# A change to a kernel

A Trainium2 kernel in Tile for eight cores. Each change is traced through the code before it is run; then its result is given, and at the end why.

## The reference

~~~python
import numpy as np
import jax
import jax.numpy as jnp
def _softmax(x, axis=-1):
    return jax.nn.softmax(x, axis=axis)
def _gelu(x):
    return jax.nn.gelu(x, approximate=True)
def _silu(x):
    return jax.nn.silu(x)
def _sigmoid(x):
    return jax.nn.sigmoid(x)
def _layernorm(x, axis=-1, eps=1e-05):
    m = jnp.mean(x, axis=axis, keepdims=True)
    v = jnp.var(x, axis=axis, keepdims=True)
    return (x - m) / jnp.sqrt(v + eps)
def _scatter_add(tgt, idx, src, axis=0):
    return tgt.at[idx].add(src)
def _segment_sum(src, seg, n):
    return jax.ops.segment_sum(src, seg, n)
kernel_name = 'mk_adaln_d1_jaxref_r4_faec64'
def setup_float32(seed: int=0):
    np.random.seed(seed)
    _w = jnp.asarray
    def _L0_attn_setup():
        import jax, jax.numpy as jnp
        import numpy as np
        Q_H, KV_H, DIM = (32, 8, 1024)
        HEAD_DIM = DIM // Q_H
        FACTOR = Q_H // KV_H
        BS, SL = (2, 512)
        key = jax.random.key(0)
        ks = jax.random.split(key, 9)
        s_in = 1.0 / np.sqrt(DIM)
        x = jax.random.normal(ks[0], (BS, SL, DIM), dtype=jnp.float32)
        wq_w = jax.random.uniform(ks[1], (DIM, Q_H * HEAD_DIM), jnp.float32, -s_in, s_in)
        wq_b = jax.random.uniform(ks[2], (Q_H * HEAD_DIM,), jnp.float32, -s_in, s_in)
        wk_w = jax.random.uniform(ks[3], (DIM, KV_H * HEAD_DIM), jnp.float32, -s_in, s_in)
        wk_b = jax.random.uniform(ks[4], (KV_H * HEAD_DIM,), jnp.float32, -s_in, s_in)
        wv_w = jax.random.uniform(ks[5], (DIM, KV_H * HEAD_DIM), jnp.float32, -s_in, s_in)
        wv_b = jax.random.uniform(ks[6], (KV_H * HEAD_DIM,), jnp.float32, -s_in, s_in)
        wo_w = jax.random.uniform(ks[7], (DIM, DIM), jnp.float32, -s_in, s_in)
        wo_b = jax.random.uniform(ks[8], (DIM,), jnp.float32, -s_in, s_in)
        return {'x': x, 'wq_w': wq_w, 'wq_b': wq_b, 'wk_w': wk_w, 'wk_b': wk_b, 'wv_w': wv_w, 'wv_b': wv_b, 'wo_w': wo_w, 'wo_b': wo_b}
    _L0_attn_in = _L0_attn_setup()
    def _L0_ffn_setup():
        import jax, jax.numpy as jnp
        import numpy as np
        LORA_SCALE = 16.0 / jnp.sqrt(16.0)
        TOP_K = 2
        key = jax.random.key(0)
        k1, k2, k3, k4 = jax.random.split(key, 4)
        B_, S, D, O, E, R = (4, 512, 1024, 1024, 4, 16)
        x = jax.random.normal(k1, (B_, S, D), dtype=jnp.float32)
        router_w = jax.random.normal(k2, (E, D), dtype=jnp.float32) * 0.02
        A = jax.random.normal(k3, (E, R, D), dtype=jnp.float32) * 0.02
        B = jax.random.normal(k4, (O,), dtype=jnp.float32)
        B = jax.random.normal(k4, (E, O, R), dtype=jnp.float32) * 0.02
        return {'x': x, 'router_w': router_w, 'A': A, 'B': B}
    _L0_ffn_in = _L0_ffn_setup()
    _L0_c = _w((lambda *s: np.random.randn(*s).astype(np.float32) * 0.05)(4, 1024))
    _L0_wmod = _w((lambda *s: np.random.randn(*s).astype(np.float32) * 0.05)(1024, 6 * 1024) * 1024 ** (-0.5))
    _d = {'L0_attn_x': _L0_attn_in['x'], 'L0_attn_wq_w': _L0_attn_in['wq_w'], 'L0_attn_wq_b': _L0_attn_in['wq_b'], 'L0_attn_wk_w': _L0_attn_in['wk_w'], 'L0_attn_wk_b': _L0_attn_in['wk_b'], 'L0_attn_wv_w': _L0_attn_in['wv_w'], 'L0_attn_wv_b': _L0_attn_in['wv_b'], 'L0_attn_wo_w': _L0_attn_in['wo_w'], 'L0_attn_wo_b': _L0_attn_in['wo_b'], 'L0_ffn_router_w': _L0_ffn_in['router_w'], 'L0_ffn_A': _L0_ffn_in['A'], 'L0_ffn_B': _L0_ffn_in['B'], 'L0_c': _L0_c, 'L0_wmod': _L0_wmod}
    _x0 = _d['L0_attn_x']
    _d['L0_attn_x'] = jax.random.normal(jax.random.fold_in(jax.random.key(0), 1), (4, 1024, 1024), dtype=_x0.dtype)
    del _x0
    return _d
def reference_float32(L0_attn_x, L0_attn_wq_w, L0_attn_wq_b, L0_attn_wk_w, L0_attn_wk_b, L0_attn_wv_w, L0_attn_wv_b, L0_attn_wo_w, L0_attn_wo_b, L0_ffn_router_w, L0_ffn_A, L0_ffn_B, L0_c, L0_wmod):
    def _L0_attn_ref(x, wq_w, wq_b, wk_w, wk_b, wv_w, wv_b, wo_w, wo_b):
        import jax, jax.numpy as jnp
        import numpy as np
        Q_H, KV_H, DIM = (32, 8, 1024)
        HEAD_DIM = DIM // Q_H
        FACTOR = Q_H // KV_H
        BS, SL = (2, 512)
        bs, sl, _ = x.shape
        q = (x @ wq_w + wq_b).reshape(bs, sl, Q_H, HEAD_DIM)
        k = (x @ wk_w + wk_b).reshape(bs, sl, KV_H, HEAD_DIM)
        v = (x @ wv_w + wv_b).reshape(bs, sl, KV_H, HEAD_DIM)
        qg = q.reshape(bs, sl, KV_H, FACTOR, HEAD_DIM)
        scale = 1.0 / jnp.sqrt(jnp.asarray(HEAD_DIM, x.dtype))
        attn = jnp.einsum('bqhfd,bkhd->bhfqk', qg, k) * scale
        att = jax.nn.softmax(attn, axis=-1)
        a = jnp.einsum('bhfqk,bkhd->bqhfd', att, v)
        a = a.reshape(bs, sl, DIM)
        return a @ wo_w + wo_b
    def _L0_ffn_ref(x, router_w, A, B):
        import jax, jax.numpy as jnp
        import numpy as np
        LORA_SCALE = 16.0 / jnp.sqrt(16.0)
        TOP_K = 2
        D = x.shape[-1]
        flat = x.reshape(-1, D)
        logits = flat @ router_w.T
        topk_vals, topk_idx = jax.lax.top_k(logits, TOP_K)
        sparse = jnp.full_like(logits, -jnp.inf)
        rows = jnp.arange(logits.shape[0])[:, None]
        sparse = sparse.at[rows, topk_idx].set(topk_vals)
        gates = jax.nn.softmax(sparse, axis=-1)
        mid = jnp.einsum('tf,erf->ter', flat, A)
        all_deltas = jnp.einsum('ter,eor->teo', mid, B) * LORA_SCALE
        delta = jnp.einsum('te,teo->to', gates, all_deltas)
        return delta.reshape(*x.shape[:-1], -1)
    x = L0_attn_x
    mod = (_silu(L0_c) @ L0_wmod).reshape(L0_c.shape[0], 6, 1, -1)
    sa, ca, ga, sb, cb, gb = (mod[:, 0], mod[:, 1], mod[:, 2], mod[:, 3], mod[:, 4], mod[:, 5])
    ga = (2 * (ga >= 0) - 1) * jnp.maximum(jnp.abs(ga), 0.25)
    gb = (2 * (gb >= 0) - 1) * jnp.maximum(jnp.abs(gb), 0.25)
    h = _layernorm(x, axis=-1) * (1 + ca) + sa
    x = x + ga * _L0_attn_ref(h, L0_attn_wq_w, L0_attn_wq_b, L0_attn_wk_w, L0_attn_wk_b, L0_attn_wv_w, L0_attn_wv_b, L0_attn_wo_w, L0_attn_wo_b)
    h = _layernorm(x, axis=-1) * (1 + cb) + sb
    x = x + gb * _L0_ffn_ref(h, L0_ffn_router_w, L0_ffn_A, L0_ffn_B)
    return x
_drawn_inputs = setup_float32
def setup_float32(seed=0):
    import zlib
    import numpy as np
    out = dict(_drawn_inputs(seed))
    spreads = {}
    factors = {'L0_attn_wq_w': 8.0,
     'L0_attn_wq_b': 8.0,
     'L0_attn_wk_w': 8.0,
     'L0_attn_wk_b': 64.0,
     'L0_attn_wv_w': 8.0,
     'L0_attn_wv_b': 8.0,
     'L0_attn_wo_w': 8.0,
     'L0_attn_wo_b': 64.0,
     'L0_ffn_router_w': 8.0,
     'L0_ffn_A': 7.579,
     'L0_ffn_B': 7.582}
    for name, (base, spread) in spreads.items():
        noise = np.random.default_rng([zlib.crc32(name.encode()), seed]).standard_normal(out[name].shape)
        drawn = base * np.exp(spread * noise) if base else spread * noise
        out[name] = jnp.asarray(drawn.astype(out[name].dtype))
    for name, factor in factors.items():
        out[name] = (out[name] * factor).astype(out[name].dtype)
    return out
def setup_inputs():
    return {k: jnp.asarray(v).astype(jnp.bfloat16) for k, v in setup_float32(0).items()}
def reference(**inputs):
    out = reference_float32(**{k: v.astype(jnp.float32) for k, v in inputs.items()})
    return jax.tree.map(lambda v: v.astype(jnp.bfloat16), out)
~~~

## The kernel

This version passes the check below.

~~~python
import contextlib
import math
import numpy as np
import concourse.bass as bass
import concourse.tile as tile
from concourse import mybir
from concourse.libnrt import PhysicalAddress, get_dma_mask_from_physical, logical_to_physical_core_id
F32 = mybir.dt.float32
F16 = mybir.dt.float16
BF16 = mybir.dt.bfloat16
ALU = mybir.AluOpType
AF = mybir.ActivationFunctionType
AX = mybir.AxisListType
PSUM = bass.MemoryType.PSUM
EXP_SHIFT = -85.0
SAFE = (2.5e-34, 1e30)
CHUNKS = [(0, 1), (2,), (3,)]
UNITS = 3
IN_ORDER = (mybir.EngineType.PE, mybir.EngineType.Activation, mybir.EngineType.DVE)
PARTS = [[(0, 4), (4, 8)]] * 3 + [[(0, 4), (4, 7), (7, 8)]]
ENGINES_SAME, ENGINES_CROSS = 16, 8
SYNC_DEP = mybir.DependencyInfo(mybir.DependencyClass.Sync, mybir.DependencyReason.DATA)
def input_shard_spec():
    return {"L0_attn_x": (("core_a", "core_b"), "hbm", None)}
def _peer(arm, rank):
    phys = logical_to_physical_core_id(arm.logical - arm.logical % 8 + rank, arm.node_id_4)
    me = int(arm) % 128
    pa = PhysicalAddress.from_phys(phys, node_id=arm.node_id_4)
    mask = get_dma_mask_from_physical(me, phys)
    return {"pid": pa.pnc, "routing_id": pa.rid, "dma_engine_mask": mask}, bin(mask).count("1")
LARGE, SMALL, NONE = range(3)
class Jobs:
    def __init__(self):
        self.queue, self.now, self.held, self.closed = [], 0, None, False
    def add(self, name, gen, *behind, kind=LARGE):
        self.queue.append([name, gen, 0, kind, behind])
    def ready(self, *kinds):
        return next((j for j in self.queue if j[3] in kinds and self.may_run(j)), None)
    def may_run(self, job):
        return job[2] <= self.now and not any(k[0] in job[4] for k in self.queue)
    def advance(self, job):
        try:
            size, wait, held, job[3] = next(job[1])
        except StopIteration:
            size, wait, held = 0.0, 0, False
            self.queue.remove(job)
        job[2] = self.now + wait
        if held:
            self.held = job
        elif self.held is job:
            self.held = None
        return size
    def first_slot(self, credit):
        self.now += 1
        self.closed = False
        while credit > 0:
            job = self.held or self.ready(LARGE, SMALL)
            if job is None:
                return
            size = self.advance(job)
            credit -= size
            self.closed = size > 0 and self.held is None
            if self.closed:
                return
    def second_slot(self):
        if self.held is None and not self.closed and (job := self.ready(SMALL)):
            self.advance(job)
        seen = []
        while job := next((j for j in self.queue if j[3] == NONE and j not in seen), None):
            seen.append(job)
            while job in self.queue and job[3] == NONE and self.may_run(job):
                self.advance(job)
    def finish(self, name):
        while any(j[0] == name for j in self.queue):
            self.advance(self.held or next(j for j in self.queue if j[0] == name))
    def drain(self):
        while self.queue:
            self.now += 1
            for job in list(self.queue):
                if job in self.queue and self.may_run(job):
                    self.advance(job)
                    while self.held:
                        self.advance(job)
def kernel(tc, ins, outs):
    nc = tc.nc
    x, wmod, cin = ins["L0_attn_x"], ins["L0_wmod"], ins["L0_c"]
    wq, wk, wv, wo = (ins["L0_attn_w%s_w" % k] for k in "qkvo")
    bq, bk, bv, bo = (ins["L0_attn_w%s_b" % k] for k in "qkvo")
    router, A, B = ins["L0_ffn_router_w"], ins["L0_ffn_A"], ins["L0_ffn_B"]
    out = outs[0][:, :, :].rearrange("b s d -> (b s) d")
    groups = [list(range(8))]
    pool_only = [mybir.EngineType.Pool]
    pid = nc.partition_id()
    batch = pid // 2
    def after(inst, *earlier):
        for e in earlier:
            tc.add_manual_dep(inst.ins, e.ins.name, SYNC_DEP, reason="keeps the DMA queues free for the exchange")
    with (
        tc.sbuf_pool(name="cst", bufs=1) as cst,
        tc.sbuf_pool(name="wrk", bufs=3) as wrk,
        tc.sbuf_pool(name="ppool", bufs=8) as ppool,
        tc.tile_pool(name="psO", bufs=1, space=PSUM) as psO,
        tc.tile_pool(name="psM", bufs=1, space=PSUM) as psM,
        tc.tile_pool(name="dram", bufs=1, space=bass.MemoryType.DRAM) as dram,
        contextlib.ExitStack() as stack,
    ):
        early_cm = tc.tile_pool(name="psE", bufs=6, space=PSUM)
        psE = early_cm.__enter__()
        nc.scalar.preload_act_table_set("natural_log_exp_and_others")
        csb = cst.tile([32, 128], BF16, name="csb")
        nc.sync.dma_start(csb[:], cin[:, :].rearrange("b (c p) -> (b c) p", p=128))
        ident_d = nc.inline_tensor(np.eye(128, dtype=np.float32))
        identf = cst.tile([128, 128], F32, name="identf")
        nc.scalar.dma_start(identf[:], ident_d[:])
        xs = cst.tile([128, 4, 1024], BF16, name="xs")
        xrows = x[0].rearrange("(t p) d -> p t d", p=128)
        wmA = cst.tile([128, 8, 256], BF16, name="wmA")
        wmB = cst.tile([128, 8, 512], BF16, name="wmB")
        wmv = wmod[:, :].rearrange("(c p) n -> p c n", p=128)
        for t in range(2):
            nc.sync.dma_start(xs[:, t], xrows[:, t])
        nc.sync.dma_start(wmA[:], wmv[:, :, bass.ds(pid * 256, 256)])
        for t in range(2, 4):
            nc.sync.dma_start(xs[:, t], xrows[:, t])
        wks = cst.tile([128, 8, 256], BF16, name="wks")
        nc.sync.dma_start(wks[:], wk[:, :].rearrange("(c p) n -> p c n", p=128))
        brow = cst.tile([10, 128], BF16, name="brow")
        for i in range(2):
            nc.gpsimd.dma_start(
                brow[4 * i : 4 * i + 4, :].rearrange("g (j d) -> g j d", j=4),
                bq[512 * i : 512 * i + 512].rearrange("(j f d) -> f j d", j=4, f=4),
            )
        nc.gpsimd.dma_start(brow[8:10, :], bk[:].rearrange("(g p) -> g p", p=128))
        bvb = cst.tile([128, 256], BF16, name="bvb")
        nc.gpsimd.dma_start(bvb[:], bv[:].unsqueeze(0).to_broadcast([128, 256]))
        mallA = cst.tile([128, 8, 8], F32, name="mallA")
        mallB = cst.tile([128, 8, 16], F32, name="mallB")
        KT = [cst.tile([128, 2, 512], F16, name="KT%d" % k) for k in range(2)]
        V = [[cst.tile([128, 4, 4, 33], F16, name="V%d%d" % (k, i)) for i in range(2)] for k in range(2)]
        land = dram.tile([3, 8, 128, 1024], BF16, name="land")
        again = dram.tile([4, 8, 128, 1024], BF16, name="again")
        counts = cst.tile([128, 8, 1], F32, name="counts")
        last = cst.tile([128, 2, 8, 512], BF16, name="last")
        cc = stack.enter_context(tc.collective(
            replica_groups=groups, sems=13,
            shared_outs=[mallA[:], mallB[:], KT[1][:], V[1][0][:], V[1][1][:], land[:], last[:], again[:], counts[:]],
        ))
        s_mod, s_k, s_v, s_y = cc.sems[0:2], cc.sems[2:4], cc.sems[4:6], cc.sems[6:11]
        s_count, s_again = cc.sems[11:13]
        stack.enter_context(tc.manual_schedule(engines=set(IN_ORDER)))
        epsv = cst.tile([128, 1], F32, name="epsv")
        nc.vector.memset(epsv[:], 1e-5)
        sil = cst.tile([32, 128], F32, name="sil")
        nc.vector.tensor_scalar(sil[:], csb[:], -80.0, -1.0, ALU.max, ALU.mult)
        nc.scalar.activation(sil[:], sil[:], AF.Exp)
        nc.scalar.activation(sil[:], sil[:], AF.Ln, bias=1.0)
        nc.scalar.activation(sil[:], sil[:], AF.Exp, scale=-1.0)
        ident = cst.tile([128, 128], F16, name="ident")
        nc.vector.tensor_copy(ident[:], identf[:])
        identb = cst.tile([128, 128], BF16, name="identb")
        nc.vector.tensor_copy(identb[:], identf[:])
        silh = cst.tile([32, 128], F16, name="silh")
        nc.vector.tensor_mul(silh[:], sil[:], csb[:])
        tp = psM.tile([128, 32], F16, tag="m", name="tp")
        nc.tensor.transpose(tp[:], silh[:], ident[0:32, 0:32])
        silT = cst.tile([128, 4, 8], F16, name="silT")
        modA = cst.tile([128, 16], F32, name="modA")
        modB = cst.tile([128, 32], F32, name="modB")
        def modulation(wm, nb, mall, sem, mod):
            mps = psM.tile([128, nb, 4], F32, tag="m", name="mps")
            for c in range(8):
                for j in range(nb):
                    nc.tensor.matmul(
                        mps[:, j, :], wm[:, c, j * 128 : (j + 1) * 128], silT[:, :, c],
                        start=(c == 0 and j == 0), stop=(c == 7 and j == nb - 1),
                    )
            yield
            mloc = cst.tile([128, nb * 4], F32, name="mloc%d" % nb)
            evacs["mod%d" % nb] = nc.vector.tensor_copy(mloc[:], mps[:].rearrange("p j b -> p (j b)"))
            inc = cc.remote_dma_broadcast_einops(mall[:], mloc[:], remote_sem=sem, repeat="R p f -> S p R f")
            cc.wait_inc(sem, inc, acquire=[mall[:]])
            yield
            nc.vector.tensor_copy(
                mod[:], mall[:].rearrange("p r (j b) -> p (r j) b", b=4)[:, :, bass.ds(batch, 1)].rearrange("p n b -> p (n b)")
            )
            yield
        evacs = {}
        sa, ca = modA[:, 0:8], modA[:, 8:16]
        ga, sb, cb, gb = (modB[:, 8 * v : 8 * v + 8] for v in range(4))
        first_mod = modulation(wmA, 2, mallA, s_mod[0], modA)
        hT = [cst.tile([128, 512], F16, name="hT%d" % c) for c in range(8)]
        xh = cst.tile([128, 4, 1024], F16, name="xh", tag="xh_osb")
        tps = [psE.tile([128, 2, 512], F16, tag="e", name="tps%d" % k) for k in range(4)]
        warm = psO.tile([128, 512], F32, tag="o", name="warm")
        stats = [cst.tile([128, 12], F32, name="st%d" % t) for t in range(4)]
        mvs = [cst.tile([128, 4], F32, name="mv%d" % t) for t in range(4)]
        def ln_stats(t):
            nc.vector.bn_stats(stats[t][:, 0:6], xs[:, t, 0:512])
            nc.vector.bn_stats(stats[t][:, 6:12], xs[:, t, 512:1024])
            nc.vector.bn_aggr(mvs[t][:, 0:2], stats[t][:])
            nc.scalar.activation(mvs[t][:, 2:3], mvs[t][:, 1:2], AF.Ln, bias=epsv[:])
            nc.scalar.activation(mvs[t][:, 2:3], mvs[t][:, 2:3], AF.Exp, scale=-0.5)
        def ln_apply(t, on_act):
            mean, rstd, nmr = mvs[t][:, 0:1], mvs[t][:, 2:3], mvs[t][:, 3:4]
            if on_act:
                nc.vector.scalar_tensor_tensor(nmr, mean, -1.0, rstd, ALU.mult, ALU.mult)
                nc.scalar.activation(xh[:, t], xs[:, t], AF.Identity, bias=nmr, scale=rstd)
            else:
                nc.vector.tensor_scalar(xh[:, t], xs[:, t], mean, rstd, ALU.subtract, ALU.mult)
        def turn(t):
            for c in range(8):
                nc.tensor.transpose(tps[c // 2][:, c % 2, t * 128 : (t + 1) * 128], xh[:, t, c * 128 : (c + 1) * 128], ident[:])
        def warm_up(t, n):
            for k in range(n):
                nc.tensor.matmul(warm[:], identb[:], xs[:, t, 0:512], start=True, stop=True)
        bps = psM.tile([128, 10], BF16, tag="m", name="bps")
        bcol = cst.tile([128, 10], F32, name="bcol")
        ln_stats(0)
        nc.vector.tensor_copy(silT[:].rearrange("p b c -> p (b c)"), tp[:])
        warm_up(0, 5)
        ln_stats(1)
        ln_apply(0, True)
        next(first_mod)
        next(first_mod)
        ln_apply(1, True)
        turn(0)
        ln_stats(2)
        turn(1)
        ln_stats(3)
        ln_apply(2, False)
        warm_up(1, 1)
        nc.tensor.transpose(bps[:], brow[:], identb[0:10, 0:10])
        nc.vector.tensor_copy(bcol[:], bps[:])
        turn(2)
        next(first_mod)
        nc.vector.tensor_scalar_add(ca, ca, 1.0)
        ln_apply(3, False)
        turn(3)
        for c in (0, 2, 1, 3, 4, 6, 5, 7):
            src = tps[c // 2][:, c % 2]
            if c // 2 % 2 == 0:
                nc.vector.tensor_scalar(hT[c][:], src, ca[:, c : c + 1], sa[:, c : c + 1], ALU.mult, ALU.add)
            else:
                nc.scalar.activation(hT[c][:], src, AF.Identity, bias=sa[:, c : c + 1], scale=ca[:, c : c + 1])
        wqs = cst.tile([128, 8, 1024], BF16, name="wqs")
        wqv = wq[:, :].rearrange("(c p) n -> p c n", p=128)
        wvs = cst.tile([128, 8, 256], BF16, name="wvs")
        after(nc.sync.dma_start(wqs[:, :, 0:512], wqv[:, :, 0:512]), evacs["mod2"])
        after(nc.sync.dma_start(wvs[:], wv[:, :].rearrange("(c p) n -> p c n", p=128)), evacs["mod2"])
        for i in range(2):
            nc.gpsimd.memset(V[0][i][:, :, :, 32:33], 1.0)
        QT = cst.tile([128, 8, 512], F16, name="QT")
        wqg = wqs[:].rearrange("p c (i j f d) -> p c i f j d", i=2, j=4, f=4)
        def send_pair(dst, src, sem):
            for arm in tc.SwitchCoreId(pool_only):
                to, n = _peer(arm, (arm.logical % 8) ^ 1)
                assert n == ENGINES_SAME
                cc.remote_dma(dst, src, remote_sem=sem, **to)
            cc.wait_inc(sem, ENGINES_SAME, acquire=[dst])
        def k_proj(i, pool, tag, split=(1, 3, 5)):
            ps = pool.tile([128, 512], F32, tag=tag, name="kps")
            for n, c in enumerate((0, 2, 1, 3, 4, 6, 5, 7)):
                nc.tensor.matmul(ps[:], wks[:, c, i * 128 : (i + 1) * 128], hT[c][:], start=(n == 0), stop=(n == 7))
                if n in split:
                    yield 2.0, 0, True, LARGE
            if i == 0:
                for h in range(2):
                    nc.scalar.activation(KT[0][:, 0, 256 * h : 256 * h + 256], ps[:, 256 * h : 256 * h + 256], AF.Identity, bias=bcol[:, 8:9])
            else:
                nc.vector.tensor_scalar_add(KT[0][:, 1], ps[:], bcol[:, 9:10])
            send_pair(KT[1][:, i], KT[0][:, i], s_k[i])
            yield 2.0, 0, False, NONE
        ordered = {}
        def q_order(g):
            wqp = wrk.tile([128, 8, 128], BF16, name="wqp", tag="wqp", bufs=2)
            nc.vector.tensor_copy(wqp[:].rearrange("p c (j d) -> p c j d", d=32), wqg[:, :, g // 4, g % 4])
            return wqp
        def q_proj(g, pool, tag, split=(1, 3, 5)):
            wqp = ordered.pop(g) if g in ordered else q_order(g)
            ps = pool.tile([128, 512], F32, tag=tag, name="qps")
            for c in range(8):
                nc.tensor.matmul(ps[:], wqp[:, c], hT[c][:], start=(c == 0), stop=(c == 7))
                if c in split:
                    yield 2.0, 0, True, LARGE
            halves = (0, 256, 512) if g == 0 else (0, 512)
            for lo, hi in zip(halves, halves[1:]):
                nc.vector.tensor_scalar_add(QT[:, g, lo:hi], ps[:, lo:hi], bcol[:, g : g + 1])
            yield 2.0, 0, False, NONE
            if g < 7:
                ordered[g + 1] = q_order(g + 1)
            yield 0.0, 0, False, NONE
        def v_proj(i, pool, tag):
            ps = pool.tile([128, 4, 4, 32], F32, tag=tag, name="vps")
            for t in range(4):
                for c in range(8):
                    nc.tensor.matmul(
                        ps[:, t].rearrange("p j d -> p (j d)"), hT[c][:, t * 128 : (t + 1) * 128], wvs[:, c, i * 128 : (i + 1) * 128],
                        start=(c == 0), stop=(c == 7),
                    )
                if t < 3:
                    yield 3.0 if i == 0 and t == 1 else 2.0 if i else 1.5, 0, True, LARGE
            evacs["v%d" % i] = nc.vector.tensor_add(
                V[0][i][:, :, :, 0:32], ps[:],
                bvb[:, i * 128 : (i + 1) * 128].rearrange("p (j d) -> p j d", d=32).unsqueeze(1).to_broadcast([128, 4, 4, 32]),
            )
            send_pair(V[1][i][:], V[0][i][:], s_v[i])
            yield 2.0, 0, False, NONE
        ordered[0] = q_order(0)
        for gen in (k_proj(0, psE, "e"), q_proj(0, psE, "e")):
            for _ in gen:
                pass
        early_cm.__exit__(None, None, None)
        score_cm = tc.tile_pool(name="psS", bufs=2, space=PSUM, reuse_waits="tile")
        psS = score_cm.__enter__()
        wos = cst.tile([128, 8, 1024], BF16, name="wos")
        arows = cst.tile([68, 1024], BF16, name="arows")
        bsb = cst.tile([128, 8, 4, 16], BF16, name="bsb")
        bob = cst.tile([128, 1024], BF16, name="bob")
        def middle_loads():
            after(nc.sync.dma_start(wqs[:, :, 512:1024], wqv[:, :, 512:1024]), evacs["v0"])
            after(nc.sync.dma_start(wmB[:], wmv[:, :, bass.ds(2048 + pid * 512, 512)]), evacs["v0"])
            yield 0.0, 0, False, NONE
        def late_loads():
            first = nc.sync.dma_start(bob[:], bo[:].unsqueeze(0).to_broadcast([128, 1024]))
            after(first, evacs["mod4"])
            wov = wo[:, :].rearrange("(cc j f d) n -> j d cc f n", cc=2, j=4, f=4)
            for j in range(4):
                for i in range(2):
                    after(nc.sync.dma_start(wos[32 * j : 32 * j + 32, 4 * i : 4 * i + 4], wov[j, :, i]), evacs["mod4"])
            after(nc.sync.dma_start(arows[0:64, :], A[:, :, :].rearrange("e r d -> (e r) d")), evacs["mod4"])
            after(nc.sync.dma_start(arows[64:68, :], router[:, :]), evacs["mod4"])
            for e in range(4):
                after(nc.sync.dma_start(bsb[:, :, e], B[e].rearrange("(c p) r -> p c r", p=128)), evacs["mod4"])
        wog = wos[:].bitcast(F16)
        gabc = cst.tile([128, 1024], F16, name="gabc")
        gw = cst.tile([128, 1024], F32, name="gw")
        ART = cst.tile([128, 8, 68], F16, name="ART")
        ARM = cst.tile([128, 8, 68], F16, name="ARM")
        abias = cst.tile([128, 68], F32, name="abias")
        bg = cst.tile([128, 8, 64], F16, name="bg")
        BG = cst.tile([64, 1024], F16, name="BG")
        gah = cst.tile([128, 8], F16, name="gah")
        sbh = cst.tile([128, 8], F16, name="sbh")
        sgn = cst.tile([128, 8], F32, name="sgn")
        def second_modulation():
            mod = modulation(wmB, 4, mallB, s_mod[1], modB)
            next(mod)
            next(mod)
            yield 1.0, 0, False, NONE
            late_loads()
            yield 0.0, 4, False, NONE
            next(mod)
            nc.gpsimd.tensor_scalar_add(cb, cb, 1.0)
            for g_ in (ga, gb):
                nc.gpsimd.tensor_scalar(sgn[:], g_, 0.0, 2.0, ALU.is_ge, ALU.mult)
                nc.gpsimd.tensor_scalar_add(sgn[:], sgn[:], -1.0)
                nc.gpsimd.tensor_mul(g_, g_, sgn[:])
                nc.gpsimd.tensor_scalar_max(g_, g_, 0.25)
                nc.gpsimd.tensor_mul(g_, g_, sgn[:])
            nc.gpsimd.tensor_copy(gah[:], ga)
            nc.gpsimd.tensor_copy(sbh[:], sb)
            yield 0.0, 1, False, NONE
        def gates():
            for hf in range(2):
                ps = psM.tile([128, 512], F32, tag="m", name="gps")
                for k in range(4):
                    c = hf * 4 + k
                    nc.tensor.matmul(ps[:, k * 128 : (k + 1) * 128], gah[:, c : c + 1].to_broadcast([128, 128]), ident[:], start=True, stop=True)
                nc.vector.tensor_copy(gabc[:, hf * 512 : (hf + 1) * 512], ps[:])
                yield 1.0, 1, False, NONE if hf else SMALL
            nc.gpsimd.tensor_mul(gw[:], bob[:], gabc[:])
            for c in range(8):
                nc.vector.tensor_mul(wog[:, c], wos[:, c], gabc[:])
                yield 0.0, 1, False, NONE
        def ffn_weights():
            for hf in range(2):
                ps = psM.tile([128, 4, 68], BF16, tag="m", name="aps")
                for k in range(4):
                    c = hf * 4 + k
                    nc.tensor.transpose(ps[:, k], arows[:, c * 128 : (c + 1) * 128], identb[0:68, 0:68])
                nc.vector.tensor_copy(ART[:, hf * 4 : hf * 4 + 4], ps[:])
                for k in range(4):
                    c = hf * 4 + k
                    nc.vector.tensor_scalar_mul(ARM[:, c], ART[:, c], cb[:, c : c + 1])
                yield 1.0, 1, False, SMALL
            ps = psM.tile([128, 68], F32, tag="m", name="abps")
            for c in range(8):
                nc.tensor.matmul(ps[:], sbh[:, c : c + 1].to_broadcast([128, 128]), ART[:, c], start=(c == 0), stop=(c == 7))
            nc.vector.tensor_copy(abias[:], ps[:])
            yield 1.0, 1, False, NONE
            for c in range(8):
                nc.vector.tensor_scalar(bg[:, c], bsb[:, c].rearrange("p e r -> p (e r)"), gb[:, c : c + 1], 4.0, ALU.mult, ALU.mult)
            yield 1.0, 1, False, SMALL
            ps = psM.tile([64, 8, 128], F16, tag="m", name="bgps")
            for c in range(8):
                nc.tensor.transpose(ps[:, c], bg[:, c], ident[:])
            nc.vector.tensor_copy(BG[:], ps[:].rearrange("p c q -> p (c q)"))
            yield 2.0, 1, False, NONE
        scale = 1.0 / math.sqrt(32.0)
        osb = cst.tile([128, 4, 1024], F16, name="osb", tag="xh_osb")
        late, x1s, sts = {}, {}, {}
        def bank(shape, dtype, name):
            pool, tag = (late["pool"], "l") if late else (psM, "m")
            return pool.tile(shape, dtype, tag=tag, name=name)
        recips = cst.tile([128, 4, 8, 4], F32, name="recips")
        ones = cst.tile([128, 1], F32, name="ones")
        nc.gpsimd.memset(ones[:], 1.0)
        count = cst.tile([128, 1], F32, name="count")
        low = cst.tile([128, 128], F32, name="low")
        def share_count():
            r = recips[:].rearrange("p t g j -> p (t g j)")
            nc.vector.tensor_scalar(low[:], r, SAFE[0], None, ALU.is_ge)
            nc.vector.scalar_tensor_tensor(low[:], r, SAFE[1], low[:], ALU.is_le, ALU.mult, accum_out=count[:])
            inc = cc.remote_dma_broadcast_einops(counts[:], count[:], remote_sem=s_count, repeat="R p f -> S p R f")
            cc.wait_inc(s_count, inc, acquire=[counts[:]])
        def out_of_range(engines):
            ps = bank([1, 8], F32, "cps")
            nc.tensor.matmul(ps[:], ones[:], counts[:].rearrange("p r f -> p (r f)"), start=True, stop=True)
            total = cst.tile([1, 1], F32, name="total")
            bad = cst.tile([1, 1], mybir.dt.int32, name="bad")
            nc.vector.reduce_sum(total[:], ps[:], axis=AX.X)
            nc.vector.tensor_scalar(bad[:], total[:], -1.0, 8.0 * 128 * 128, ALU.mult, ALU.add)
            return nc.values_load(
                bad[0:1, 0:1], engines=engines, min_val=0, max_val=8 * 128 * 128,
                skip_runtime_bounds_check_because="it counts some of that many reciprocals",
            )
        def exact(t, g):
            i = g // 4
            for j in range(4):
                rows = slice(32 * j, 32 * j + 32)
                m = wrk.tile([128, 4], F32, name="m", tag="m4", bufs=1)
                pe = wrk.tile([128, 8, 128], BF16, name="pe", tag="pe", bufs=1)
                pT = wrk.tile([128, 8, 128], BF16, name="pT", tag="pT", bufs=1)
                s2 = [bank([128, 512], F32, "s2") for _ in range(2)]
                for k in range(2):
                    nc.tensor.matmul(s2[k][:], QT[rows, g, t * 128 : (t + 1) * 128], KT[k][rows, i, :], start=True, stop=True)
                    nc.vector.reduce_max(m[:, k : k + 1], s2[k][:], axis=AX.X)
                nc.vector.tensor_max(m[:, 2:3], m[:, 0:1], m[:, 1:2])
                nc.vector.tensor_scalar_mul(m[:, 3:4], m[:, 2:3], -scale)
                for k in range(2):
                    nc.scalar.activation(pe[:, 4 * k : 4 * k + 4].rearrange("p a b -> p (a b)"), s2[k][:], AF.Exp, bias=m[:, 3:4], scale=scale)
                ps = bank([128, 8, 128], BF16, "ptp")
                for c in range(8):
                    nc.tensor.transpose(ps[:, c], pe[:, c], identb[:])
                nc.vector.tensor_copy(pT[:], ps[:])
                ps = bank([128, 33], F32, "ops")
                for c in range(8):
                    nc.tensor.matmul(ps[:], pT[:, c], V[c // 4][i][:, c % 4, j, :], start=(c == 0), stop=(c == 7))
                r = recips[:, t, g, j : j + 1]
                nc.vector.reciprocal(r, ps[:, 32:33])
                nc.vector.tensor_scalar_mul(osb[:, t, g * 128 + 32 * j : g * 128 + 32 * j + 32], ps[:, 0:32], r)
        ptiles, otile, pv_left = {}, {}, {}
        def blocks(unit):
            ch, g, kg, j = unit
            kpu = 4 // len(CHUNKS[ch])
            return range(kg * kpu, (kg + 1) * kpu), CHUNKS[ch]
        def scores(units):
            sp = psS.tile([128, UNITS, 512], F32, tag="s", name="sp")
            n = len(units)
            for kk in range(4):
                for u, (ch, g, kg, j) in enumerate(units):
                    kts, tiles = blocks(units[u])
                    if kk < len(kts):
                        kt, nq = kts[kk], 128 * len(tiles)
                        nc.tensor.matmul(
                            sp[:, u, kk * nq : (kk + 1) * nq],
                            KT[kt // 4][32 * j : 32 * j + 32, g // 4, kt % 4 * 128 : (kt % 4 + 1) * 128],
                            QT[32 * j : 32 * j + 32, g, tiles[0] * 128 : tiles[0] * 128 + nq],
                            start=True, stop=True,
                        )
            pt = ppool.tile([128, UNITS, 512], BF16, tag="p", name="pt")
            nc.scalar.activation(pt[:, 0:n], sp[:, 0:n], AF.Exp, bias=EXP_SHIFT, scale=scale)
            for u in range(n):
                ptiles[units[u]] = pt[:, u]
        def pv(unit):
            ch, g, kg, j = unit
            kts, tiles = blocks(unit)
            n, t0 = len(tiles), tiles[0]
            whole = 8 * n
            left = pv_left.setdefault((ch, g), whole)
            if left == whole:
                otile[0] = psO.tile([128, n, 4, 33], F32, tag="o", name="ot")
            ot, pt = otile[0], ptiles.pop(unit)
            for k, kt in enumerate(kts):
                for t in range(n):
                    nc.tensor.matmul(
                        ot[:, t, j, :], pt[:, (k * n + t) * 128 : (k * n + t + 1) * 128], V[kt // 4][g // 4][:, kt % 4, j, :],
                        start=(left == whole and k == 0 and t == 0),
                        stop=(left == 1 and k == len(kts) - 1 and t == n - 1),
                    )
            pv_left[ch, g] = left - 1
            if left > 1:
                return False
            rl = recips[:, t0 : t0 + n, g, :].unsqueeze(3)
            nc.vector.reciprocal(rl, ot[:, :, :, 32:33])
            nc.vector.tensor_mul(
                osb[:, t0 : t0 + n, g * 128 : (g + 1) * 128].rearrange("p t (j d) -> p t j d", d=32),
                ot[:, :, :, 0:32], rl.to_broadcast([128, n, 4, 32]),
            )
            if (ch, g) == (2, 7):
                share_count()
            for t in tiles:
                for k, (lo, hi) in enumerate(PARTS[t]):
                    if hi == g + 1:
                        jobs.add("part%d%d" % (t, k), project(t, lo, hi), "gates", "part%d%d" % (t, k - 1))
                        if hi == 8:
                            jobs.add("tail%d" % t, tail(t), "ffn", "part%d%d" % (t, k), kind=NONE)
            return True
        ysb = cst.tile([128, 4, 1024], BF16, name="ysb")
        def project(t, lo, hi):
            n = hi - lo
            if lo == 0 and t in x1s:
                nc.vector.tensor_add(x1s[t][:], xs[:, t], gw[:])
            elif lo == 0:
                x1s[t] = wrk.tile([128, 1024], F32, name="x1", tag="x1", bufs=4)
                sts[t] = wrk.tile([128, 2, 6], F32, name="st2", tag="st2", bufs=4)
                nc.gpsimd.tensor_add(x1s[t][:], xs[:, t], gw[:])
            x1 = x1s[t]
            ps = bank([128, n, 128], F16, "otp")
            oT = wrk.tile([128, 4, 128], F16, name="oT", tag="oT")
            for c in range(n):
                nc.tensor.transpose(ps[:, c], osb[:, t, (lo + c) * 128 : (lo + c + 1) * 128], ident[:])
            if late:
                nc.scalar.copy(oT[:, 0:n], ps[:])
            else:
                nc.vector.tensor_copy(oT[:, 0:n], ps[:])
            yield n / 4, 1, False, LARGE
            for nh in range(2):
                cols = slice(nh * 512, (nh + 1) * 512)
                ps = bank([128, 512], F32, "wops")
                for c in range(n):
                    nc.tensor.matmul(ps[:], oT[:, c], wog[:, lo + c, cols], start=(c == 0), stop=(c == n - 1))
                    if c == 1 and n > 2:
                        yield 2.0, 0, True, LARGE
                nc.vector.tensor_add(x1[:, cols], ps[:], x1[:, cols])
                if hi == 8:
                    if not late:
                        yield 2.0, 0, False, NONE
                    nc.vector.bn_stats(sts[t][:, nh], x1[:, cols])
                yield 2.0, 0, False, LARGE
        def tail(t, redo=False):
            final = t == 3 and not redo
            x1 = x1s[t]
            mv = wrk.tile([128, 2], F32, name="mv2", tag="mv2")
            nc.vector.bn_aggr(mv[:], sts[t][:].rearrange("p a b -> p (a b)"))
            rstd = wrk.tile([128, 1], F32, name="rstd2", tag="rstd2")
            nc.scalar.activation(rstd[:], mv[:, 1:2], AF.Ln, bias=epsv[:])
            nc.scalar.activation(rstd[:], rstd[:], AF.Exp, scale=-0.5)
            yield 0.0, 1, False, NONE
            xh2 = wrk.tile([128, 1024], F16, name="xh2", tag="xh2")
            for nh in range(2):
                cols = slice(nh * 512, (nh + 1) * 512)
                nc.vector.tensor_scalar(xh2[:, cols], x1[:, cols], mv[:, 0:1], rstd[:], ALU.subtract, ALU.mult)
            yield 0.0, 1, False, LARGE
            ps = bank([128, 8, 128], F16, "htp")
            hT2 = wrk.tile([128, 8, 128], F16, name="hT2", tag="hT2")
            for c in range(8):
                nc.tensor.transpose(ps[:, c], xh2[:, c * 128 : (c + 1) * 128], ident[:])
            if final:
                nc.scalar.copy(hT2[:, 0:4], ps[:, 0:4])
                nc.vector.tensor_copy(hT2[:, 4:8], ps[:, 4:8])
            else:
                nc.vector.tensor_copy(hT2[:], ps[:])
            yield 2.0, 1, False, SMALL
            ps = bank([128, 68], F32, "mips")
            for c in range(8):
                nc.tensor.matmul(ps[:], hT2[:, c], ARM[:, c], start=(c == 0), stop=(c == 7))
            ml = wrk.tile([128, 72], F32, name="ml", tag="ml")
            nc.vector.memset(ml[:, 68:72], -3.0e38)
            nc.vector.tensor_add(ml[:, 0:68], ps[:], abias[:])
            top = wrk.tile([128, 8], F32, name="top", tag="top")
            yield 2.0, 0, False, NONE
            nc.vector.max(top[:], ml[:, 64:72])
            nm = wrk.tile([128, 1], F32, name="nm", tag="nm")
            nc.vector.tensor_scalar_mul(nm[:], top[:, 0:1], -1.0)
            yield 0.0, 1, False, NONE
            ex = wrk.tile([128, 4], F32, name="ex", tag="ex")
            nc.scalar.activation(ex[:], ml[:, 64:68], AF.Exp, bias=nm[:])
            yield 0.0, 1, False, NONE
            gt = wrk.tile([128, 4, 1], F32, name="gt", tag="gt")
            gs = wrk.tile([128, 1], F32, name="gs", tag="gs")
            nc.vector.scalar_tensor_tensor(
                gt[:].rearrange("p e o -> p (e o)"), ml[:, 64:68], top[:, 1:2], ex[:], ALU.is_ge, ALU.mult, accum_out=gs[:]
            )
            nc.vector.reciprocal(gs[:], gs[:])
            mg = wrk.tile([128, 4, 16], F16, name="mg", tag="mg")
            nc.vector.scalar_tensor_tensor(
                mg[:], ml[:, 0:64].rearrange("p (e r) -> p e r", r=16), gs[:], gt[:].to_broadcast([128, 4, 16]), ALU.mult, ALU.mult
            )
            yield 0.0, 1, False, SMALL
            ps = bank([64, 128], F16, "mgps")
            nc.tensor.transpose(ps[:], mg[:].rearrange("p e r -> p (e r)"), ident[:])
            mgT = wrk.tile([64, 128], F16, name="mgT", tag="mgT")
            nc.vector.tensor_copy(mgT[:], ps[:])
            yield 1.0, 1, False, SMALL
            for nh in range(2):
                cols = slice(nh * 512, (nh + 1) * 512)
                ps = bank([128, 512], F32, "dps")
                nc.tensor.matmul(ps[:], mgT[:], BG[:, cols], start=True, stop=True)
                nc.vector.tensor_add(ysb[:, t, cols], ps[:], x1[:, cols])
                if final:
                    send(t, nh)
                yield 1.0, 1, False, NONE if nh else SMALL
            if not final and not redo:
                send(t, None)
        ov = out.rearrange("(r t p) d -> t p r d", t=4, p=128)
        def send(t, nh):
            cols = slice(0, 1024) if nh is None else slice(nh * 512, (nh + 1) * 512)
            sem = s_y[t + (nh or 0)]
            whole = land[t] if nh is None else last[:, nh]
            for arm in tc.SwitchCoreId(pool_only):
                rank = arm.logical % 8
                if rank == 0:
                    cc.wait_inc(sem, 3 * ENGINES_SAME + 4 * ENGINES_CROSS, acquire=[whole])
                else:
                    to, n = _peer(arm, 0)
                    assert n == (ENGINES_SAME if rank < 4 else ENGINES_CROSS)
                    dst = land[t, rank] if nh is None else last[:, nh, rank]
                    cc.remote_dma(dst, ysb[:, t, cols], remote_sem=sem, **to)
            with tc.If(pid == 0):
                nc.sync.dma_start(ov[t, :, 0, cols], ysb[:, t, cols])
                if nh is None:
                    nc.sync.dma_start(ov[t, :, 1:8], land[t, 1:8].rearrange("r p d -> p r d"))
                else:
                    nc.sync.dma_start(ov[t, :, 1:4, cols], last[:, nh, 1:4])
                    nc.scalar.dma_start(ov[t, :, 4:8, cols], last[:, nh, 4:8])
        def send_again():
            for arm in tc.SwitchCoreId(pool_only):
                rank = arm.logical % 8
                if rank == 0:
                    cc.wait_inc(s_again, 4 * (3 * ENGINES_SAME + 4 * ENGINES_CROSS), acquire=[again[:]])
                else:
                    to, n = _peer(arm, 0)
                    for t in range(4):
                        cc.remote_dma(again[t, rank], ysb[:, t], remote_sem=s_again, **to)
            with tc.If(pid == 0):
                for t in range(4):
                    nc.scalar.dma_start(ov[t, :, 0], ysb[:, t])
                    nc.scalar.dma_start(ov[t, :, 1:8], again[t, 1:8].rearrange("r p d -> p r d"))
        jobs = Jobs()
        jobs.add("q1", q_proj(1, psM, "m", (2, 5)))
        jobs.add("v0", v_proj(0, psM, "m"))
        jobs.add("middle", middle_loads(), "v0", kind=NONE)
        for g in (2, 3):
            jobs.add("q%d" % g, q_proj(g, psM, "m"))
        jobs.add("k1", k_proj(1, psM, "m"))
        jobs.add("v1", v_proj(1, psM, "m"))
        jobs.add("mod", second_modulation(), "v1")
        jobs.add("q4", q_proj(4, psM, "m"), "v1")
        jobs.add("gates", gates(), "mod")
        jobs.add("q5", q_proj(5, psM, "m"), "q4")
        jobs.add("ffn", ffn_weights(), "mod")
        for g in (6, 7):
            jobs.add("q%d" % g, q_proj(g, psM, "m"), "q%d" % (g - 1))
        runs = [(0, 0), (1, 0), (0, 4), (1, 4), (2, 0), (2, 4)]
        units = [(ch, g, kg, j) for ch, g0 in runs for g in range(g0, g0 + 4) for kg in range(2 * len(CHUNKS[ch])) for j in range(4)]
        steps = [units[k : k + UNITS] for k in range(0, len(units), UNITS)]
        done, group_end = [], False
        for n, step in enumerate(steps):
            for ch, g, kg, j in step:
                jobs.finish("q%d" % g)
                if g >= 4:
                    jobs.finish("k1")
            scores(step)
            values_first, group_end = jobs.closed and not group_end, False
            if not values_first:
                jobs.first_slot(3.0 if n < 6 else 2.0)
            if n >= 6:
                jobs.finish("v0")
                for _ in range(4):
                    if not units or units[0] not in done:
                        break
                    if units[0][1] == 4:
                        jobs.finish("v1")
                    if group_end := pv(units.pop(0)):
                        break
            if values_first:
                jobs.first_slot(3.0 if n < 6 else 2.0)
            jobs.second_slot()
            if n:
                done += steps[n - 1]
        while units:
            pv(units.pop(0))
        score_cm.__exit__(None, None, None)
        late["pool"] = stack.enter_context(tc.tile_pool(name="psL", bufs=6, space=PSUM, reuse_waits="tile"))
        jobs.drain()
        with tc.If(out_of_range(mybir.ALL_ENGINES), preferred_fallthrough_block=False):
            for t in range(4):
                for g in range(8):
                    exact(t, g)
                for gen in (project(t, 0, 4), project(t, 4, 8), tail(t, redo=True)):
                    for _ in gen:
                        pass
            send_again()
~~~

## The check

Each version is built for the chip and then run in the instruction-level simulator with its race detector on. The run must end, and the outputs must be finite and agree with the reference within bounds. A version can fail by a data race, a semaphore race, a deadlock, NaN or inf, wrong values, a read of memory that it has not written, or a refusal by the build. The simulator fills memory that was never written with NaN and refuses most reads of bytes that still belong to an earlier tile. Tile gives a tile its slot at its first write; tiles of one tag take their slots in the order in which the code first writes them, while other ready work may be reordered; a deadlock over slots is found when the kernel is built.

## Change 1, to the kernel above

~~~diff
--- before.py
+++ after.py
@@ -12,8 +12,8 @@
 AF = mybir.ActivationFunctionType
 AX = mybir.AxisListType
 PSUM = bass.MemoryType.PSUM
-EXP_SHIFT = -85.0
-SAFE = (2.5e-34, 1e30)
+EXP_SHIFT = -91.0
+SAFE = (1e-31, 4e33)
 CHUNKS = [(0, 1), (2,), (3,)]
 UNITS = 3
 IN_ORDER = (mybir.EngineType.PE, mybir.EngineType.Activation, mybir.EngineType.DVE)
@@ -402,13 +402,13 @@
         def bank(shape, dtype, name):
             pool, tag = (late["pool"], "l") if late else (psM, "m")
             return pool.tile(shape, dtype, tag=tag, name=name)
-        recips = cst.tile([128, 4, 8, 4], F32, name="recips")
+        denoms = cst.tile([128, 4, 8, 4], F32, name="denoms")
         ones = cst.tile([128, 1], F32, name="ones")
         nc.gpsimd.memset(ones[:], 1.0)
         count = cst.tile([128, 1], F32, name="count")
         low = cst.tile([128, 128], F32, name="low")
         def share_count():
-            r = recips[:].rearrange("p t g j -> p (t g j)")
+            r = denoms[:].rearrange("p t g j -> p (t g j)")
             nc.vector.tensor_scalar(low[:], r, SAFE[0], None, ALU.is_ge)
             nc.vector.scalar_tensor_tensor(low[:], r, SAFE[1], low[:], ALU.is_le, ALU.mult, accum_out=count[:])
             inc = cc.remote_dma_broadcast_einops(counts[:], count[:], remote_sem=s_count, repeat="R p f -> S p R f")
@@ -446,7 +446,7 @@
                 ps = bank([128, 33], F32, "ops")
                 for c in range(8):
                     nc.tensor.matmul(ps[:], pT[:, c], V[c // 4][i][:, c % 4, j, :], start=(c == 0), stop=(c == 7))
-                r = recips[:, t, g, j : j + 1]
+                r = denoms[:, t, g, j : j + 1]
                 nc.vector.reciprocal(r, ps[:, 32:33])
                 nc.vector.tensor_scalar_mul(osb[:, t, g * 128 + 32 * j : g * 128 + 32 * j + 32], ps[:, 0:32], r)
         ptiles, otile, pv_left = {}, {}, {}
@@ -491,11 +491,13 @@
             pv_left[ch, g] = left - 1
             if left > 1:
                 return False
-            rl = recips[:, t0 : t0 + n, g, :].unsqueeze(3)
-            nc.vector.reciprocal(rl, ot[:, :, :, 32:33])
+            den = denoms[:, t0 : t0 + n, g, :].unsqueeze(3)
+            nc.vector.tensor_scalar_max(den, ot[:, :, :, 32:33], 1e-37)
+            rl = wrk.tile([128, n, 4, 1], F32, name="rl", tag="rl")
+            nc.vector.reciprocal(rl[:], den)
             nc.vector.tensor_mul(
                 osb[:, t0 : t0 + n, g * 128 : (g + 1) * 128].rearrange("p t (j d) -> p t j d", d=32),
-                ot[:, :, :, 0:32], rl.to_broadcast([128, n, 4, 32]),
+                ot[:, :, :, 0:32], rl[:].to_broadcast([128, n, 4, 32]),
             )
             if (ch, g) == (2, 7):
                 share_count()
~~~

### Trace

1. The diff, hunk by hunk.
 - `EXP_SHIFT` goes from -85 to -91, and `SAFE` from `(2.5e-34, 1e30)` to `(1e-31, 4e33)`. The first is the bias of the Exp in `scores`; the second is read in `share_count`.
 - `recips` becomes `denoms`, with the same shape [128,4,8,4] F32 in `cst`. `share_count` reads it under the new name.
 - In `exact`, `r` is now a slice of `denoms`.
 - In `pv`, `denoms` receives `max(ot[..., 32:33], 1e-37)`. A new tile `rl` ([128,n,4,1] F32, pool `wrk`, tag "rl", three slots) receives its reciprocal. The multiply into `osb` reads `rl[:]`.
 - No semaphore or PSUM tag changes.

2. Names. Does any line still read `recips`? Its uses were the allocation, `share_count`, `exact` and `pv`, and all four are in the diff. `rl` in `pv` was an access pattern and is now a tile. Its two uses are `nc.vector.reciprocal(rl[:], den)` and `rl[:].to_broadcast([128, n, 4, 32])`, both with the subscript that yields an access pattern. No stale name is left.

3. Shapes. With chunk (0, 1), n=2 and t0=0, so `denoms[:, 0:2, g, :]` is [128,2,4] and `unsqueeze(3)` makes it [128,2,4,1]. `ot[:, :, :, 32:33]` is [128,2,4,1], and so is `rl`. The broadcast [128,2,4,32] matches `ot[:, :, :, 0:32]`. With chunk (2,), n=1 and t0=2: [128,1,4,1] throughout. With chunk (3,), t0=3 and the same shapes. Every element count agrees.

4. Operand legality. `tensor_scalar_max` runs on VectorE with one PSUM input, F32, and an SBUF output. The Trainium skill's PSUM page allows VectorE one tensor input from PSUM. The reciprocal now reads and writes SBUF only. The multiply still has one PSUM input, `ot`, and one SBUF input, `rl`. 1e-37 is above the smallest normal fp32 (1.18e-38), and its reciprocal 1e37 is finite.

5. Ordering of the three vector operations. Is `den` read by the reciprocal before it has landed? The Trainium skill's VectorE page warns that a same-engine read after a write is not safe without a wait. Here `denoms` and `rl` are tiles whose accesses are tracked, and the dependency from writer to reader carries the wait. `manual_schedule` fixes engine order only, and the code's order is max, reciprocal, multiply. Nothing reads ahead of its writer.

6. Slots of tag "rl". The groups are 8 with n=2, then n=1 groups interleaved: runs (0,0), (1,0), (0,4), (1,4), (2,0), (2,4), four groups each, 24 tiles in all.
 - Tiles 1, 2, 3 take the three slots.
 - Tile 4's write needs tile 1's release, which follows tile 1's multiply on the same engine, three groups earlier.
 - Tile 24 needs tile 21's multiply, also earlier.
 No slot waits on a later instruction, so no cycle forms. The slot is sized for the larger shape, 32 bytes, so alternating n fits.

7. The PSUM tile `ot`. The psO pool has one slot. The next group's first matmul waits for the last reader of `ot`. Formerly that was the multiply after the reciprocal; now it is the multiply after the max. Both readers of `ot` are tracked, so the write to the bank waits for both. The chain is one operation longer only.

8. Space. The `cst` tiles come to about 141,070 bytes per partition, `ppool` to 8 × 3072 = 24,576, and `wrk` before the change to about 42,410 (x1 16,384; xh2 and hT2 6,144 each; wqp 4,096; pe and pT 2,048 each; oT 3,072; the rest small). That is about 208,056 of about 212,800, leaving about 4.7 KB less small padding. The new tag adds 3 × 32 = 96 bytes, and `denoms` replaces `recips` at equal size. It fits.

9. Coverage of `share_count`. It runs at (2,7), the last group of the last run. Columns t=0,1 come from chunk 0, t=2 from chunk 1 and t=3 from chunk 2, each with g 0..7. All 16·8 = 128 columns are written before, the last by the max directly ahead. No unwritten byte is read.

10. The meaning of the range. Before, reciprocals in [2.5e-34, 1e30] meant denominators in [1e-30, 4e33]. Now the stored quantity is the denominator and the bounds are [1e-31, 4e33], so the conversion is in the right direction. `is_ge` with the low bound and `is_le` with the high bound still count good entries, against 8·128·128. A swapped bound would have flagged everything; this does not.

11. Is the shift of -91 sound for the data? q has spread near 0.144·32 = 4.6, and k near 4.6 with a bias of 1.15. Scaled scores have spread about 22. A row maximum is typically near 69; the smallest |q| among 131,072 rows is about half the usual, putting the lowest maximum roughly at 25 to 30. exp(25-91) is about 2e-29, above 1e-31. The largest score over 1.3e8 pairs is about 145 to 155, giving exp(64) about 6e27, far below 4e33. Both ends hold.

12. Precision of `pt` in BF16. Terms below 1.2e-38 may vanish, so at the low limit 1e-31 each lost term is 1e-7 of the sum; for 1024 keys that is at most about 1e-4. The numerator and denominator both use the same rounded weights through the column of ones. Nothing visible is lost.

13. Does an out-of-range row bring NaN? A zero denominator now becomes 1e-37, and 0 · 1e37 = 0, finite; such a row fails `>= 1e-31` and is counted bad. Overflow to inf needs a score near 179, later than the 173 before. Should a row be flagged, `exact` overwrites `osb` through its own maximum.

14. `exact` stores reciprocals into `denoms`. Does anything then read those as denominators? `share_count` came before the branch, and its reads are ordered ahead by the tile's history. After the branch only `r` itself is read by the next multiply. The mixed meaning is harmless.

15. Weighing. The riskiest new access is the reciprocal's write into the recycled "rl" slot, closed by the multiply three groups earlier on the same engine. The range conversion is consistent and the shift leaves margin at both ends. No fault was found; the forecast is a pass.

Verdict before the run: it passes the check (chance of passing: 92 in 100).

### Result

The version passed the check.

## Why change 1 passed

A near version produced NaN or inf:

~~~text
concourse.bass_interp.WorkerFailure: Worker process crashed during simulation: 1 (exit code 1), 2 (exit code 1), 3 (exit code 1), 4 (exit code 1), 5 (exit code 1), 6 (exit code 1), 7 (exit code 1), 8 (exit code 1)
Worker 1 raised bass_rust.NonfiniteError: dt.float32@sp_872_set:[[1536, 128], [1, 1536]]_acted has 235 nonfinite elements, 0.11952718098958333%
(The other workers' errors are in this exception's `raised`, and on stderr.)
~~~

From that version to this one:

~~~diff
--- before.py
+++ after.py
@@ -13,6 +13,6 @@
 AX = mybir.AxisListType
 PSUM = bass.MemoryType.PSUM
-EXP_SHIFT = 20.0
-SAFE = (2.5e-34, 1e30)
+EXP_SHIFT = -91.0
+SAFE = (1e-31, 4e33)
 CHUNKS = [(0, 1), (2,), (3,)]
 UNITS = 3
@@ -403,5 +403,5 @@
             pool, tag = (late["pool"], "l") if late else (psM, "m")
             return pool.tile(shape, dtype, tag=tag, name=name)
-        recips = cst.tile([128, 4, 8, 4], F32, name="recips")
+        denoms = cst.tile([128, 4, 8, 4], F32, name="denoms")
         ones = cst.tile([128, 1], F32, name="ones")
         nc.gpsimd.memset(ones[:], 1.0)
@@ -409,5 +409,5 @@
         low = cst.tile([128, 128], F32, name="low")
         def share_count():
-            r = recips[:].rearrange("p t g j -> p (t g j)")
+            r = denoms[:].rearrange("p t g j -> p (t g j)")
             nc.vector.tensor_scalar(low[:], r, SAFE[0], None, ALU.is_ge)
             nc.vector.scalar_tensor_tensor(low[:], r, SAFE[1], low[:], ALU.is_le, ALU.mult, accum_out=count[:])
@@ -447,5 +447,5 @@
                 for c in range(8):
                     nc.tensor.matmul(ps[:], pT[:, c], V[c // 4][i][:, c % 4, j, :], start=(c == 0), stop=(c == 7))
-                r = recips[:, t, g, j : j + 1]
+                r = denoms[:, t, g, j : j + 1]
                 nc.vector.reciprocal(r, ps[:, 32:33])
                 nc.vector.tensor_scalar_mul(osb[:, t, g * 128 + 32 * j : g * 128 + 32 * j + 32], ps[:, 0:32], r)
@@ -492,9 +492,11 @@
             if left > 1:
                 return False
-            rl = recips[:, t0 : t0 + n, g, :].unsqueeze(3)
-            nc.vector.reciprocal(rl, ot[:, :, :, 32:33])
+            den = denoms[:, t0 : t0 + n, g, :].unsqueeze(3)
+            nc.vector.tensor_scalar_max(den, ot[:, :, :, 32:33], 1e-37)
+            rl = wrk.tile([128, n, 4, 1], F32, name="rl", tag="rl")
+            nc.vector.reciprocal(rl[:], den)
             nc.vector.tensor_mul(
                 osb[:, t0 : t0 + n, g * 128 : (g + 1) * 128].rearrange("p t (j d) -> p t j d", d=32),
-                ot[:, :, :, 0:32], rl.to_broadcast([128, n, 4, 32]),
+                ot[:, :, :, 0:32], rl[:].to_broadcast([128, n, 4, 32]),
             )
             if (ch, g) == (2, 7):
~~~

The easiest place to break is the exponent in `scores`: `nc.scalar.activation(pt[:, 0:n], sp[:, 0:n], AF.Exp, bias=EXP_SHIFT, scale=scale)`. No row maximum is subtracted there, so the constant alone keeps the result finite. fp32 overflows when scaled score plus bias passes about 88.7. With `EXP_SHIFT = 20.0` any scaled score above about 69 becomes inf; the message reports exactly that on an activation output, `sp_872_set:[[1536, 128], [1, 1536]]_acted`, with 235 of 196,608 elements nonfinite. 1536 is `UNITS` times 512, one `sp` tile. With `EXP_SHIFT = -91.0` the limit is about 179.7, and the passing run shows no score reached it.

At the low end, the new line `nc.vector.tensor_scalar_max(den, ot[:, :, :, 32:33], 1e-37)` keeps a denominator that underflowed to zero from giving an infinite reciprocal. The range test follows the change of quantity: `denoms` holds denominators, so `SAFE = (1e-31, 4e33)` bounds them directly, and entries outside send the kernel to `exact`. Whether any row took that branch is not shown. The deciding rule is fp32 range, from the code and confirmed by the message.

On a chip. No chip run of this version is shown, and a pass in the simulator leaves that open.

The trace in hindsight. The forecast was right; steps 10, 11 and 13 decided it, though step 11's score spread is an estimate, not a count.
Step 6 is loosely worded, but not false, in "The groups are 8 with n=2, then n=1 groups interleaved": `runs` starts (0,0), (1,0), (0,4), so n=1 groups come between the n=2 ones; its total of 24 holds.
Step 10 is right in "denominators in [1e-30, 4e33]": the reciprocal of 2.5e-34 is 4e33 and of 1e30 is 1e-30. The new upper bound is the same, and the new low one is ten times lower, the 1e-31 that the step gives.
Step 8's total agrees with the printed shapes: the `wrk` tiles it calls "the rest small" come to about 2.5 KB and are counted in its 42,410; the build settles that it fits.

To carry over. When a softmax uses a fixed shift instead of a row maximum, compute the score at which fp32 exp overflows and the sum at which it underflows, and check that the range test bounds the quantity now stored.
